# Cross-attention kernel: layer-0 value rows taken by PE transpose, setup loads regrouped, head and exp schedule rebalanced, final LayerNorm affine moved to VectorE

A Trainium2 kernel in raw Bass, reviewed for correctness before it was run.

## The reference

~~~python
import numpy as np
import jax
import jax.numpy as jnp
def _softmax(x, axis=-1):
    return jax.nn.softmax(x, axis=axis)
def _gelu(x):
    return jax.nn.gelu(x, approximate=True)
def _silu(x):
    return jax.nn.silu(x)
def _sigmoid(x):
    return jax.nn.sigmoid(x)
def _layernorm(x, axis=-1, eps=1e-05):
    m = jnp.mean(x, axis=axis, keepdims=True)
    v = jnp.var(x, axis=axis, keepdims=True)
    return (x - m) / jnp.sqrt(v + eps)
def _scatter_add(tgt, idx, src, axis=0):
    return tgt.at[idx].add(src)
def _segment_sum(src, seg, n):
    return jax.ops.segment_sum(src, seg, n)
kernel_name = 'mk_xattn_seq_d2_seqx_r4_a64215'
def setup_inputs(seed: int=0):
    np.random.seed(seed)
    _w = jnp.asarray
    def _rec_inputs():
        import jax
        import jax.numpy as jnp
        _rk = jax.random.key(seed)
        x = -0.000125 + 0.9999 * jax.random.normal(jax.random.fold_in(_rk, 1), (4, 1024, 256), jnp.float32)
        _lenS = 1024 - jax.random.randint(jax.random.fold_in(_rk, 7), (4,), 0, max(1, 1024 // 4) + 1, jnp.int32)
        _lenS2 = 77 - jax.random.randint(jax.random.fold_in(_rk, 8), (4,), 0, max(1, 77 // 4) + 1, jnp.int32)
        _ctx_1024P = jax.random.normal(jax.random.fold_in(_rk, 11), (4, 16, 256), jnp.float32)
        _ctx_1024c = jax.random.dirichlet(jax.random.fold_in(_rk, 511), 0.3 * jnp.ones((16,), jnp.float32), (4, 77))
        _ctx_1024t = jnp.einsum('bsk,bkd->bsd', _ctx_1024c, _ctx_1024P)
        _ctx_1024t = _ctx_1024t * jax.lax.rsqrt(jnp.mean(jnp.square(_ctx_1024t)) + 1e-12) * 0.953939
        ctx_1024 = -1.52775e-05 + 0.999936 * (_ctx_1024t + 0.3 * jax.random.normal(jax.random.fold_in(_rk, 611), (4, 77, 256), jnp.float32))
        fside_Bx16xSxS2_0 = -1.47943e-05 + 1.00017 * jax.random.normal(jax.random.fold_in(_rk, 12), (4, 16, 1024, 77), jnp.float32)
        return (x, ctx_1024, fside_Bx16xSxS2_0)
    x, ctx_1024, fside_Bx16xSxS2_0 = _rec_inputs()
    def _L0_xattn_setup():
        import jax, jax.numpy as jnp
        import numpy as np
        B, N, D = (16, 512, 256)
        def _linear_params(key, d, scale):
            kw, kb = jax.random.split(key)
            W = jax.random.uniform(kw, (d, d), jnp.float32, -scale, scale)
            b = jax.random.uniform(kb, (d,), jnp.float32, -scale, scale)
            return (W, b)
        key = jax.random.key(seed)
        ks = jax.random.split(key, 9)
        scale = 1.0 / np.sqrt(D)
        x1 = jax.random.normal(ks[0], (B, N, D), jnp.float32)
        x2 = jax.random.normal(ks[1], (B, N, D), jnp.float32)
        Wq, bq = _linear_params(ks[2], D, scale)
        Wk, bk = _linear_params(ks[3], D, scale)
        Wv, bv = _linear_params(ks[4], D, scale)
        W1, b1 = _linear_params(ks[5], D, scale)
        W2, b2 = _linear_params(ks[6], D, scale)
        W3, b3 = _linear_params(ks[7], D, scale)
        gamma = jax.random.normal(ks[8], (1,), jnp.float32) * 0.1
        return {'x1': x1, 'x2': x2, 'Wq': Wq, 'bq': bq, 'Wk': Wk, 'bk': bk, 'Wv': Wv, 'bv': bv, 'W1': W1, 'b1': b1, 'W2': W2, 'b2': b2, 'W3': W3, 'b3': b3, 'gamma': gamma}
    _L0_xattn_all = _L0_xattn_setup()
    _L0_xattn_in = {k: v for k, v in _L0_xattn_all.items() if k in ('Wq', 'bq', 'Wk', 'bk', 'Wv', 'bv', 'W1', 'b1', 'W2', 'b2', 'W3', 'b3', 'gamma')}
    del _L0_xattn_all
    def _L1_xattn_setup():
        import jax, jax.numpy as jnp
        import numpy as np
        N_HEADS = 16
        D_MODEL = 256
        D_K = 64
        D_V = 64
        LN_EPS = 1e-06
        key = jax.random.key(seed)
        ks = jax.random.split(key, 16)
        B, L, D = (4, 128, D_MODEL)
        s = 1.0 / np.sqrt(D)
        return {'q': jax.random.normal(ks[0], (B, L, D), jnp.float32), 'k': jax.random.normal(ks[1], (B, L, D), jnp.float32), 'v': jax.random.normal(ks[2], (B, L, D), jnp.float32), 'bias': jax.random.normal(ks[3], (B, N_HEADS, L, L), jnp.float32), 'graph_attn_bias': jax.random.normal(ks[4], (B, N_HEADS, L, L), jnp.float32), 'wq': jax.random.normal(ks[5], (D, N_HEADS * D_K), jnp.float32) * s, 'bq': jnp.zeros((N_HEADS * D_K,), jnp.float32), 'wk': jax.random.normal(ks[6], (D, N_HEADS * D_K), jnp.float32) * s, 'bk': jnp.zeros((N_HEADS * D_K,), jnp.float32), 'wv': jax.random.normal(ks[7], (D, N_HEADS * D_V), jnp.float32) * s, 'bv': jnp.zeros((N_HEADS * D_V,), jnp.float32), 'wo': jax.random.normal(ks[8], (N_HEADS * D_V, D), jnp.float32) * s, 'bo': jnp.zeros((D,), jnp.float32), 'ln_g': jnp.ones((D,), jnp.float32), 'ln_b': jnp.zeros((D,), jnp.float32)}
    _L1_xattn_all = _L1_xattn_setup()
    _L1_xattn_in = {k: v for k, v in _L1_xattn_all.items() if k in ('wq', 'bq', 'wk', 'bk', 'wv', 'bv', 'wo', 'bo', 'ln_g', 'ln_b')}
    del _L1_xattn_all
    return {'x': x, 'ctx_1024': ctx_1024, 'fside_Bx16xSxS2_0': fside_Bx16xSxS2_0, 'L0_xattn_Wq': _L0_xattn_in['Wq'], 'L0_xattn_bq': _L0_xattn_in['bq'], 'L0_xattn_Wk': _L0_xattn_in['Wk'], 'L0_xattn_bk': _L0_xattn_in['bk'], 'L0_xattn_Wv': _L0_xattn_in['Wv'], 'L0_xattn_bv': _L0_xattn_in['bv'], 'L0_xattn_W1': _L0_xattn_in['W1'], 'L0_xattn_b1': _L0_xattn_in['b1'], 'L0_xattn_W2': _L0_xattn_in['W2'], 'L0_xattn_b2': _L0_xattn_in['b2'], 'L0_xattn_W3': _L0_xattn_in['W3'], 'L0_xattn_b3': _L0_xattn_in['b3'], 'L0_xattn_gamma': _L0_xattn_in['gamma'], 'L1_xattn_wq': _L1_xattn_in['wq'], 'L1_xattn_bq': _L1_xattn_in['bq'], 'L1_xattn_wk': _L1_xattn_in['wk'], 'L1_xattn_bk': _L1_xattn_in['bk'], 'L1_xattn_wv': _L1_xattn_in['wv'], 'L1_xattn_bv': _L1_xattn_in['bv'], 'L1_xattn_wo': _L1_xattn_in['wo'], 'L1_xattn_bo': _L1_xattn_in['bo'], 'L1_xattn_ln_g': _L1_xattn_in['ln_g'], 'L1_xattn_ln_b': _L1_xattn_in['ln_b']}
def reference(x, ctx_1024, fside_Bx16xSxS2_0, L0_xattn_Wq, L0_xattn_bq, L0_xattn_Wk, L0_xattn_bk, L0_xattn_Wv, L0_xattn_bv, L0_xattn_W1, L0_xattn_b1, L0_xattn_W2, L0_xattn_b2, L0_xattn_W3, L0_xattn_b3, L0_xattn_gamma, L1_xattn_wq, L1_xattn_bq, L1_xattn_wk, L1_xattn_bk, L1_xattn_wv, L1_xattn_bv, L1_xattn_wo, L1_xattn_bo, L1_xattn_ln_g, L1_xattn_ln_b):
    import jax
    import jax.numpy as jnp
    def _L0_xattn_ref(x1, x2, Wq, bq, Wk, bk, Wv, bv, W1, b1, W2, b2, W3, b3, gamma):
        import jax, jax.numpy as jnp
        import numpy as np
        B, N, D = (16, 512, 256)
        def _linear_params(key, d, scale):
            kw, kb = jax.random.split(key)
            W = jax.random.uniform(kw, (d, d), jnp.float32, -scale, scale)
            b = jax.random.uniform(kb, (d,), jnp.float32, -scale, scale)
            return (W, b)
        q = jnp.einsum('bnd,ed->bne', x1, Wq) + bq
        k = jnp.einsum('bnd,ed->bne', x2, Wk) + bk
        v = jnp.einsum('bnd,ed->bne', x2, Wv) + bv
        energy = jnp.einsum('bik,bjk->bij', q, k)
        attn = jax.nn.softmax(energy, axis=-1)
        out = jnp.einsum('bij,bjk->bik', attn, v)
        s = jnp.einsum('bnd,ed->bne', out, W1) + b1 + jnp.einsum('bnd,ed->bne', out, W2) + b2 + jnp.einsum('bnd,ed->bne', out, W3) + b3
        out = out * jax.nn.sigmoid(s)
        return gamma * out + x1
    def _L1_xattn_ref(q, k, v, bias, graph_attn_bias, wq, bq, wk, bk, wv, bv, wo, bo, ln_g, ln_b):
        import jax, jax.numpy as jnp
        import numpy as np
        N_HEADS = 16
        D_MODEL = 256
        D_K = 64
        D_V = 64
        LN_EPS = 1e-06
        B, Lq, D = q.shape
        H, dk, dv = (N_HEADS, D_K, D_V)
        residual = q
        qh = (q @ wq + bq).reshape(B, Lq, H, dk).transpose(0, 2, 1, 3)
        kh = (k @ wk + bk).reshape(B, k.shape[1], H, dk).transpose(0, 2, 1, 3)
        vh = (v @ wv + bv).reshape(B, v.shape[1], H, dv).transpose(0, 2, 1, 3)
        scores = jnp.einsum('bhqd,bhkd->bhqk', qh / np.sqrt(dk).astype(qh.dtype), kh)
        scores = scores + bias + graph_attn_bias
        weights = jax.nn.softmax(scores, axis=-1)
        ctx = jnp.einsum('bhqk,bhkd->bhqd', weights, vh)
        ctx = ctx.transpose(0, 2, 1, 3).reshape(B, Lq, H * dv)
        out = ctx @ wo + bo + residual
        mu = jnp.mean(out, axis=-1, keepdims=True)
        var = jnp.var(out, axis=-1, keepdims=True)
        out = (out - mu) * jax.lax.rsqrt(var + LN_EPS) * ln_g + ln_b
        return out
    x = _L0_xattn_ref(x, ctx_1024, L0_xattn_Wq, L0_xattn_bq, L0_xattn_Wk, L0_xattn_bk, L0_xattn_Wv, L0_xattn_bv, L0_xattn_W1, L0_xattn_b1, L0_xattn_W2, L0_xattn_b2, L0_xattn_W3, L0_xattn_b3, L0_xattn_gamma)
    x = _L1_xattn_ref(x, ctx_1024, ctx_1024, fside_Bx16xSxS2_0, fside_Bx16xSxS2_0, L1_xattn_wq, L1_xattn_bq, L1_xattn_wk, L1_xattn_bk, L1_xattn_wv, L1_xattn_bv, L1_xattn_wo, L1_xattn_bo, L1_xattn_ln_g, L1_xattn_ln_b)
    return x
_drawn_inputs = setup_inputs
def setup_inputs(seed=0):
    import zlib
    import numpy as np
    out = dict(_drawn_inputs(seed))
    spreads = {'L1_xattn_bq': (0.0, 0.1),
     'L1_xattn_bk': (0.0, 2.0),
     'L1_xattn_bv': (0.0, 0.1),
     'L1_xattn_bo': (0.0, 0.1),
     'L1_xattn_ln_g': (1.0, 0.2),
     'L1_xattn_ln_b': (0.0, 0.1)}
    factors = {'L0_xattn_Wq': 4.978,
     'L0_xattn_bq': 8.0,
     'L0_xattn_Wk': 4.965,
     'L0_xattn_bk': 200.0,
     'L0_xattn_Wv': 4.23,
     'L0_xattn_bv': 26.144,
     'L0_xattn_W1': 8.0,
     'L0_xattn_b1': 200.0,
     'L0_xattn_W2': 8.0,
     'L0_xattn_b2': 200.0,
     'L0_xattn_W3': 8.0,
     'L0_xattn_b3': 200.0}
    for name, (base, spread) in spreads.items():
        noise = np.random.default_rng([zlib.crc32(name.encode()), seed]).standard_normal(out[name].shape)
        drawn = base * np.exp(spread * noise) if base else spread * noise
        out[name] = jnp.asarray(drawn.astype(out[name].dtype))
    for name, factor in factors.items():
        out[name] = (out[name] * factor).astype(out[name].dtype)
    return out
~~~

## The kernel before

This version passed the check below.

Parts that the change does not touch are left out, as marked.

~~~python
from contextlib import ExitStack
import concourse.bass as bass
from concourse import mybir
F32 = mybir.dt.float32
F32R = mybir.dt.float32r
ALU = mybir.AluOpType
ACT = mybir.ActivationFunctionType
AX = mybir.AxisListType
P = 128
NB, SEQ, D = 4, 1024, 256
KEYS, HEADS, DK = 77, 16, 64
DC = D // P
TILES = SEQ // P
GROUP = 4
GROUPS = TILES // GROUP
X_PIECES = [(0, 4), (4, 7), (7, 8)]
PAIRS = HEADS // 2
HK = HEADS * KEYS
HKP = -(-HK // P) * P
CH = HKP // P
PW = 2 * KEYS
AK = NB * KEYS
BANK = 512
SCORE_PAIRS = [(0, 3), (3, 6), (6, 8)]
SCORE_COLS = [(a * PW, b * PW) for a, b in SCORE_PAIRS]
PT_FILLS = [(0, 4), (4, 8), (8, 10)]
PT_BANK = [0, 1, 0]
HALVES = [(0, HEADS // 2), (HEADS // 2, HEADS)]
SLOTS = 4
YSLOTS = 4
VSTRIDE = P + PW
VWIDTH = P + PAIRS * VSTRIDE
SCALE = DK ** -0.5
EPS = 1e-6
VO_FILLS = CH // 2
L0_EARLY = 4
X1T_AFTER = {4: [0], 5: [1, 2], 6: [3, 4], 7: [5]}
X1T_LATE = [6, 7]
EXP7_SPLIT = [8, 10, 11, 12]
assert SCALE == 0.125 and CH == PT_FILLS[-1][1]
C_BK0, C_BV0, C_BQ0, C_BQ1, C_BK1, C_BV1 = 0, 2, 4, 6, 14, 22
NCOLS = 30
R_BV0, R_B1, R_B2, R_B3, R_LNG, R_LNB = range(6)
def build(nc, x, xT, cT, fside, wq0, wk0T, wv0T, w1T, w2T, w3T, wqT, wk, wv, wo, cols, rows, bo, gamma, ident_in, out, rb_dram):
    x_v = x.rearrange("(b t p) d -> p b t d", b=NB, t=TILES)
    xT_v = xT.rearrange("(c p) n -> p c n", p=P)
    f_v = fside.rearrange("(t p) n -> p t n", p=P)
    out_v = out.rearrange("(t p) n -> p t n", p=P)
    with ExitStack() as ctx:
        def sb(name, shape, dt=F32):
            return ctx.enter_context(nc.sbuf_tensor(name, shape, dt))
        def sem(name):
            return ctx.enter_context(nc.semaphore(name))
# ... lines 54 to 56 left out
        vh_all = sb("vh_all", [P, PAIRS, AK])
        bq_blk = sb("bq_blk", [P, PAIRS * HEADS])
        rb_all = sb("rb_all", [HEADS, AK])
        m_all = sb("m_all", [P, DC, (NB - 1) * KEYS + P])
# ... lines 61 to 101 left out
        fs_slots = fs[:, :].rearrange("p (s n) -> p s n", s=SLOTS)
        wk_sb = fs_slots[:, 0:DC, 0:HEADS * DK]
        wv_sb = fs_slots[:, DC:2 * DC, 0:HEADS * DK]
        w123 = xrow[:, 0:3 * DC * D].rearrange("p (w n) -> p w n", w=3)
        wsum = attn[:, 0:DC * D]
        wk_hi, wk_lo = (t[:, :, 0:HEADS * DK] for t in (g_hi, g_lo))
        wv_hi, wv_lo = (t[:, 0:DC * HEADS * DK // D, :].rearrange("p (c k) n -> p c (k n)", c=DC) for t in (vo_hi, vo_lo))
        cT_hi, cT_lo = (t[:, :, :].rearrange("p i n -> p (i n)")[:, 0:DC * AK].rearrange("p (c n) -> p c n", c=DC) for t in (aT_hi, aT_lo))
        wk0_sb = work[:, 0:DC * D].rearrange("p (c n) -> p c n", c=DC)
        wv0_sb = work[:, DC * D:2 * DC * D].rearrange("p (c n) -> p c n", c=DC)
        wq0_sb = work[:, 2 * DC * D:3 * DC * D].rearrange("p (c n) -> p c n", c=DC)
        vvs_raw = [work[0:KEYS, 3 * DC * D:3 * DC * D + BANK], work[0:KEYS, 0:BANK]]
        kT0 = blk_v[:, 0:DC * AK].rearrange("p (c n) -> p c n", c=DC)
        vT0 = blk_v[:, DC * AK:2 * DC * AK].rearrange("p (c n) -> p c n", c=DC)
        cT_sb = rb1[:, 0:DC * AK].rearrange("p (c n) -> p c n", c=DC)
        bias_rows = blk_k[:, 0:4 * D].rearrange("p (r d) -> p r d", r=4)
        bq0_rep = rb1[:, DC * AK:DC * AK + DC * P].rearrange("p (c n) -> p c n", c=DC)
        ps = [ctx.enter_context(nc.psum_tensor(f"bank{i}", [P, BANK], F32)) for i in range(8)]
        S_BANK, T_BANK, O_BANK, E_BANK, X_BANK = ps[0:3], ps[3:5], ps[5], ps[6], ps[7]
        L0_BANK = [E_BANK, X_BANK]
        VO_BANK = [E_BANK, X_BANK]
        GATE_BANK = [E_BANK, X_BANK, S_BANK[1], S_BANK[2]]
        X1T_BANK = [T_BANK[1], O_BANK, S_BANK[0]]
        NG, NX = len(GATE_BANK), len(X1T_BANK)
        X1T_IN_S0 = max(i for i in range(TILES) if i % NX == 2)
        ld_ctx, ld_wk0, ld_wv0, ld_wq0, ld_wk, ld_wv = (sem(f"ld_{n}") for n in ("ctx", "wk0", "wv0", "wq0", "wk", "wv"))
        ld_w123, ld_cols, ld_vec, ld_w1 = (sem(f"ld_{n}") for n in ("w123", "cols", "vec", "w1"))
        f_loaded = [sem(f"f_loaded{i}") for i in range(SLOTS)]
        xT_loaded = sem("xT_loaded")
        x_loaded = [sem(f"x_loaded{g}") for g in range(len(X_PIECES))]
        out_stored = [sem(f"out_stored{i}") for i in range(YSLOTS)]
        consts_set, wsum_ready, su_filled, su_act, su_dve = (sem(n) for n in ("consts_set", "wsum_ready", "su_filled", "su_act", "su_dve"))
        cT_hi_ready, cT_lo_ready, w_hi_ready, w_lo_ready = (sem(n) for n in ("cT_hi_ready", "cT_lo_ready", "w_hi_ready", "w_lo_ready"))
        vvs_hi_ready, vvs_lo_ready, pads_set, bq_ready = (sem(n) for n in ("vvs_hi_ready", "vvs_lo_ready", "pads_set", "bq_ready"))
        vvs_chain, pool_chain, rb_stored, rb_loaded = (sem(n) for n in ("vvs_chain", "pool_chain", "rb_stored", "rb_loaded"))
        energy_filled, g_filled, attnT_filled = (sem(n) for n in ("energy_filled", "g_filled", "attnT_filled"))
        l0_filled, x1T_filled, vo_filled = (sem(n) for n in ("l0_filled", "x1T_filled", "vo_filled"))
        scores_filled, pT_filled, out_filled = (sem(n) for n in ("scores_filled", "pT_filled", "out_filled"))
        blk_k_ready, g_hi_ready, exp0_done, aT_hi_ready = (sem(n) for n in ("blk_k_ready", "g_hi_ready", "exp0_done", "aT_hi_ready"))
        tanh_ready, x1T_hi_ready, vo_hi_ready, pT_hi_ready, exp_done = (sem(n) for n in ("tanh_ready", "x1T_hi_ready", "vo_hi_ready", "pT_hi_ready", "exp_done"))
        blk_v_ready, e_biased, negmax0_ready, rsum0_ready, g_lo_ready = (sem(n) for n in ("blk_v_ready", "e_biased", "negmax0_ready", "rsum0_ready", "g_lo_ready"))
        aT_lo_ready, gated, x1T_lo_ready, vo_lo_ready = (sem(n) for n in ("aT_lo_ready", "gated", "x1T_lo_ready", "vo_lo_ready"))
        s_biased, negmax_ready, rsum_ready, pT_lo_ready = (sem(n) for n in ("s_biased", "negmax_ready", "rsum_ready", "pT_lo_ready"))
# ... lines 145 to 149 left out
        SETUP = ([("kT0", i, "act") for i in range(DC)] + [("vT0", i, "dve") for i in range(DC)]
# ... lines 151 to 153 left out
        N_SETUP = len(SETUP)
        FILL_OF = {(what, n): i for i, (what, n, _) in enumerate(SETUP)}
        VVS_DONE, KH_DONE = FILL_OF["vvs", NB - 1] + 1, FILL_OF["kh", PAIRS - 1] + 1
        N_PADS_EARLY, N_PADS = 7, 10
# ... lines 158 to 162 left out
        def _(sp):
# ... lines 164 to 171 left out
            def load_rb(b):
                sp.dma_start(rb1[:, :], rb_dram[bass.ds(b, 1), :].rearrange("b n -> (b n)").partition_broadcast(P)).then_inc(rb_loaded, 16)
            def store(b, s):
                sp.wait_ge(y_final, b * TILES + s + 1)
                sp.dma_start(out_v[:, bass.ds(b * TILES + s, 1), :].rearrange("p t n -> p (t n)"),
                             y[:, s % YSLOTS, :]).then_inc(out_stored[s % YSLOTS], 16)
            def batch(b, first, last):
                if not first:
                    store(b - 1, 5)
# ... lines 181 to 185 left out
                for s in range(TILES):
# ... lines 187 to 206 left out
                    if s == 6 and not last:
                        sp.wait_ge(y_summed, b * TILES + 4)
                        load_x(b + 1, 0)
            sp.dma_start(cT_sb, cT.rearrange("(c p) n -> p c n", p=P)).then_inc(ld_ctx, 16)
            sp.dma_start(wk0_sb, wk0T.rearrange("(c p) n -> p c n", p=P)).then_inc(ld_wk0, 16)
            sp.dma_start(wv0_sb, wv0T.rearrange("(c p) n -> p c n", p=P)).then_inc(ld_wv0, 16)
            sp.dma_start(wq0_sb, wq0.rearrange("(c p) n -> p c n", p=P)).then_inc(ld_wq0, 16)
            for i, w in enumerate((w1T, w2T, w3T)):
                sp.dma_start(w123[:, i, :].rearrange("p (c n) -> p c n", c=DC), w.rearrange("(c p) n -> p c n", p=P)).then_inc(ld_w123, 16)
            sp.dma_start(wk_sb, wk.rearrange("(c p) n -> p c n", p=P)).then_inc(ld_wk, 16)
            sp.dma_start(wv_sb, wv.rearrange("(c p) n -> p c n", p=P)).then_inc(ld_wv, 16)
            load_xT(0)
            sp.dma_start(wqT_sb[:, :, :], wqT.rearrange("(c p) n -> p c n", p=P)).then_inc(ld_w1, 16)
            sp.dma_start(wo_sb[:, :, :], wo.rearrange("(c p) n -> p c n", p=P)).then_inc(ld_w1, 16)
            sp.wait_ge(wsum_ready, 2)
            load_x(0, 0)
# ... lines 223 to 227 left out
            sp.wait_ge(*evacuated(FILL_OF["rb1", 0]))
            sp.dma_start(rb_dram.rearrange("b (h n) -> h b n", h=HEADS), rb_all[:, :].rearrange("h (b n) -> h b n", b=NB)).then_inc(rb_stored, 16)
            sp.wait_ge(rb_stored, 16)
            sp.wait_ge(su_filled, N_SETUP)
# ... lines 232 to 238 left out
            for i in range(YSLOTS):
                sp.wait_ge(out_stored[i], 16 * NB * TILES // YSLOTS)
        @block.tensor
        def _(pe):
            mm = nc.tensor.matmul
            def three_pass(dst, a_hi, a_lo, b_hi, b_lo, start, stop):
                mm(dst, a_hi, b_hi, start=start, stop=False)
                mm(dst, a_hi, b_lo, start=False, stop=False)
                return mm(dst, a_lo, b_hi, start=False, stop=stop)
            def setup():
                pe.wait_ge(ld_ctx, 16)
                loads = {"kT0": (ld_wk0, 16), "vT0": (ld_wv0, 16), "m": (ld_wq0, 16), "kh": (w_lo_ready, 1), "vh": (w_lo_ready, 2)}
                for i, (what, n, _) in enumerate(SETUP):
# ... lines 252 to 261 left out
                        pe.wait_ge(consts_set, 1)
                    if what == "rb1":
                        pe.wait_ge(bq_ready, 1)
                        pe.wait_ge(*evacuated(FILL_OF["kh", PAIRS - 1]))
                        for pr in range(PAIRS):
                            ins = mm(dst[0:HEADS, 0:AK], bq_blk[:, pr * HEADS:(pr + 1) * HEADS], kh_all[:, pr, :], start=pr == 0, stop=pr == PAIRS - 1)
                        ins.then_inc(su_filled, 1)
                        continue
                    if what == "vvs" and n == 0:
                        pe.wait_ge(*evacuated(FILL_OF["vT0", DC - 1]))
                        pe.wait_ge(wsum_ready, 2)
                    for c in range(DC):
                        first, last = c == 0, c == DC - 1
                        if what == "kT0":
                            ins = mm(dst[:, 0:AK], wk0_sb[:, c, n * P:(n + 1) * P], cT_sb[:, c, :], start=first, stop=last)
                        elif what == "vT0":
                            ins = mm(dst[:, 0:AK], wv0_sb[:, c, n * P:(n + 1) * P], cT_sb[:, c, :], start=first, stop=last)
                        elif what == "kh":
                            ins = three_pass(dst[:, 0:AK], wk_hi[:, c, n * P:(n + 1) * P], wk_lo[:, c, n * P:(n + 1) * P],
                                             cT_hi[:, c, :], cT_lo[:, c, :], first, last)
                        elif what == "vh":
                            ins = three_pass(dst[:, 0:AK], wv_hi[:, c, n * P:(n + 1) * P], wv_lo[:, c, n * P:(n + 1) * P],
                                             cT_hi[:, c, :], cT_lo[:, c, :], first, last)
                        elif what == "m":
                            ins = mm(dst[:, 0:AK], wq0_sb[:, c, n * P:(n + 1) * P], kT0[:, c, :], start=first, stop=last)
                        elif what == "rb0":
                            ins = mm(dst[:, 0:AK], bq0_rep[:, c, :], kT0[:, c, :], start=first, stop=last)
                        elif what == "vvs":
                            ins = mm(dst[0:KEYS, 0:D], cT_sb[:, c, n * KEYS:(n + 1) * KEYS], wv0_sb[:, c, :], start=first, stop=last)
                    if what == "vvs":
                        for c in range(DC):
                            ins = mm(dst[0:KEYS, D:2 * D], vT0[:, c, n * KEYS:(n + 1) * KEYS], wsum[:, c * D:(c + 1) * D],
                                     start=c == 0, stop=c == DC - 1)
                    ins.then_inc(su_filled, 1)
            def energy(b, g, prev):
                if prev:
                    pe.wait_ge(vo_lo_ready, b * VO_FILLS)
                for i in range(GROUP):
                    for c in range(DC):
                        ins = mm(L0_BANK[g][:, i * P:(i + 1) * P], xT_sb[:, c, (g * GROUP + i) * P:(g * GROUP + i + 1) * P],
                                 m_all[:, c, bass.ds(b * KEYS, P)], start=c == 0, stop=c == DC - 1)
                ins.then_inc(energy_filled, 1)
            def g_fill(b, n, prev):
# ... lines 305 to 314 left out
            def attnT(b, g):
# ... lines 316 to 319 left out
                ins.then_inc(attnT_filled, 1)
            def l0_out(b, i):
                if i % GROUP == 0:
                    pe.wait_ge(aT_lo_ready, b * GROUPS + i // GROUP + 1)
# ... lines 324 to 377 left out
            def pT(b, s, k, prev=True):
# ... lines 379 to 385 left out
                elif prev or s > 0:
                    pe.wait_ge(pT_lo_ready, at - (0 if k == 0 else 1))
                c0, c1 = PT_FILLS[k]
                for c in range(c0, c1):
# ... lines 390 to 403 left out
            def head(b, prev, cur):
# ... lines 405 to 415 left out
                if prev:
                    pT(b - 1, 6, 2)
                    pv(b - 1, 6, 0)
                if cur:
                    attnT(b, 0)
                if cur:
                    for n in range(3, 6):
                        g_fill(b, n, prev)
                    attnT(b, 1)
                if prev:
                    pv(b - 1, 6, 1)
                    pv(b - 1, 6, 2)
                    pT(b - 1, 7, 0)
                if cur:
                    l0_out(b, 0)
                    l0_out(b, 1)
                if prev:
                    pT(b - 1, 7, 1)
                    pT(b - 1, 7, 2)
                if cur:
                    l0_out(b, 2)
                if prev:
                    pv(b - 1, 7, 0)
                if cur:
                    l0_out(b, 3)
                if prev:
                    pv(b - 1, 7, 1)
                    pv(b - 1, 7, 2)
                if cur:
                    for i in range(L0_EARLY, TILES):
                        l0_out(b, i)
                        for j in X1T_AFTER[i]:
                            x1T(b, j, prev)
                    vo_fill(b, 0, prev)
# ... lines 450 to 477 left out
            pe.wait_ge(pads_set, N_PADS)
            pe.wait_ge(ld_w1, 32)
            batch(0, False)
            with pe.Fori(1, NB) as b:
                batch(b, True)
            head(NB, True, False)
        @block.scalar
        def _(act):
            copy = nc.scalar.copy
            act.dma_start(cols_sb[:, :], cols).then_inc(ld_cols, 16)
            act.dma_start(small[:, 0:1], gamma.partition_broadcast(P)).then_inc(ld_vec, 16)
            act.dma_start(bias_rows, rows[R_BV0:R_B3 + 1, :].partition_broadcast(P)).then_inc(ld_vec, 16)
            act.dma_start(ident[:, :], ident_in).then_inc(ld_vec, 16)
            act.dma_start(bo_sb[:, :], bo).then_inc(ld_vec, 16)
            act.dma_start(ln_gb[:, :, :], rows[R_LNG:R_LNB + 1, :].partition_broadcast(P)).then_inc(ld_vec, 16)
            def setup():
                act.wait_ge(ld_cols, 16)
                for c in range(DC):
                    ins = copy(bq0_rep[:, c, :], cols_sb[:, C_BQ0 + c:C_BQ0 + c + 1].broadcast_to([P, P]))
                ins.then_inc(consts_set, 1)
                act.wait_ge(pads_set, N_PADS_EARLY)
                for i, (what, n, who) in enumerate(SETUP):
                    src = ps[i % 8][:, 0:AK]
                    if what == "vvs":
                        act.wait_ge(*evacuated(i))
                        copy(vvs_hi[0:KEYS, n * BANK:(n + 1) * BANK], vvs_raw[n % 2]).then_inc(vvs_hi_ready, 1)
                        continue
                    if who != "act":
                        if what == "rb0":
                            copy(cT_hi, cT_sb).then_inc(cT_hi_ready, 1)
                            act.wait_ge(ld_wk, 16)
                            copy(wk_hi, wk_sb).then_inc(w_hi_ready, 1)
# ... lines 510 to 551 left out
            def exp(b, s, h0, h1):
                if h0 == 0:
                    act.wait_ge(negmax_ready, b * TILES + s + 1)
                for h in range(h0, h1):
                    e = f_slot(s, h * KEYS, (h + 1) * KEYS)
                    ins = nc.scalar.activation(e, e, ACT.Exp, bias=negmax[:, s % 2, h:h + 1], accum_out=sums[:, s % 2, h:h + 1])
                    if h + 1 in (HALVES[0][1], HALVES[1][1]):
                        ins.then_inc(exp_done, 1)
            def head(b, prev, cur):
                if prev and cur:
                    exp(b - 1, 7, 0, 8)
# ... lines 563 to 605 left out
            def batch(b, prev):
                head(b, prev, True)
                for s in range(TILES):
                    if s == 0:
                        vo_split(b, 1)
                        exp(b, 0, 0, 12)
                        vo_split(b, 2)
                        exp(b, 0, 12, HEADS)
                        vo_split(b, 3)
                        exp(b, 1, 0, 3)
                        vo_split(b, 4)
                        continue
                    if s == 1:
                        continue
                    parts = [3, 4, 6, 8, HEADS] if s == 2 else [0, 1, 4, 6, HEADS]
                    for k in range(3):
                        exp(b, s - 1, *parts[k:k + 2])
                        pT_split(b, s - 2, k)
                    exp(b, s - 1, *parts[3:])
            setup()
            act.wait_ge(vvs_lo_ready, NB)
            act.wait_ge(pads_set, N_PADS)
            batch(0, False)
            with act.Fori(1, NB) as b:
# ... lines 630 to 632 left out
        def _(dve):
            v = nc.vector
            def setup():
                dve.wait_ge(ld_cols, 16)
                v.tensor_scalar(bk8[:, :], cols_sb[:, C_BK1:C_BK1 + PAIRS], SCALE, None, ALU.mult).then_inc(wsum_ready, 1)
                dve.wait_ge(pads_set, 1)
                v.tensor_copy(bq_blk[0:DK, 0:P:HEADS + 2], cols_sb[0:DK, C_BQ1:C_BQ1 + PAIRS])
                v.tensor_copy(bq_blk[DK:P, 1:P:HEADS + 2], cols_sb[DK:P, C_BQ1:C_BQ1 + PAIRS]).then_inc(bq_ready, 1)
                for i, (what, n, who) in enumerate(SETUP):
                    if who != "dve":
                        continue
                    if what == "rb0":
                        sums_of_weights()
                        dve.wait_ge(cT_hi_ready, 1)
                        v.tensor_tensor(cT_lo, cT_sb, cT_hi, ALU.subtract).then_inc(cT_lo_ready, 1)
                    src = ps[i % 8][:, 0:AK]
                    dve.wait_ge(su_filled, i + 1)
                    if what == "vT0":
                        ins = v.tensor_scalar(vT0[:, n, :], src, cols_sb[:, C_BV0 + n:C_BV0 + n + 1], None, ALU.add)
                    elif what == "vh":
                        ins = v.tensor_scalar(vh_all[:, n, :], src, cols_sb[:, C_BV1 + n:C_BV1 + n + 1], None, ALU.add)
                    elif what == "rb0":
                        ins = v.tensor_copy(rb0[:, :], src)
                    elif what == "rb1":
                        ins = v.tensor_scalar(rb_all[:, :], ps[i % 8][0:HEADS, 0:AK], 0.5, None, ALU.mult)
                    else:
                        if n >= 2:
                            dve.wait_ge(vvs_lo_ready, n - 1)
                        v.scalar_tensor_tensor(out=vvs_raw[n % 2][:, 0:D], in0=ps[i % 8][0:KEYS, 0:D], scalar=small[0:KEYS, 0:1],
                                               in1=bias_rows[0:KEYS, 0, :], op0=ALU.mult, op1=ALU.add).then_inc(vvs_chain, 1)
                        v.tensor_tensor(vvs_raw[n % 2][:, D:2 * D], ps[i % 8][0:KEYS, D:2 * D], bias_rows[0:KEYS, 1, :],
                                        ALU.add).then_inc(su_dve, 1)
                        if n:
                            vvs_split(n - 1)
                        if n == NB - 1:
                            vvs_split(n)
                        continue
                    ins.then_inc(su_dve, 1)
            def sums_of_weights():
                dve.wait_ge(ld_w123, 48)
                v.tensor_tensor(wsum, w123[:, 0, :], w123[:, 1, :], ALU.add).then_inc(vvs_chain, 1)
                dve.wait_ge(vvs_chain, 1)
                v.tensor_tensor(wsum, wsum, w123[:, 2, :], ALU.add).then_inc(wsum_ready, 1)
                dve.wait_ge(ld_vec, 80)
                v.tensor_scalar(small[:, 0:1], small[:, 0:1], 0.5, None, ALU.mult).then_inc(vvs_chain, 1)
                v.tensor_tensor(bias_rows[:, 1, :], bias_rows[:, 1, :], bias_rows[:, 2, :], ALU.add).then_inc(vvs_chain, 1)
                dve.wait_ge(vvs_chain, 3)
                v.tensor_tensor(bias_rows[:, 1, :], bias_rows[:, 1, :], bias_rows[:, 3, :], ALU.add).then_inc(vvs_chain, 1)
                v.tensor_scalar(bias_rows[:, 0, :], bias_rows[:, 0, :], small[:, 0:1], None, ALU.mult).then_inc(vvs_chain, 1)
                dve.wait_ge(vvs_chain, 5)
                dve.wait_ge(pads_set, N_PADS_EARLY)
            def vvs_split(n):
                dve.wait_ge(vvs_hi_ready, n + 1)
                v.tensor_tensor(vvs_lo[0:KEYS, n * BANK:(n + 1) * BANK], vvs_raw[n % 2],
                                vvs_hi[0:KEYS, n * BANK:(n + 1) * BANK], ALU.subtract).then_inc(vvs_lo_ready, 1)
            def blk_k_copy(b, prev):
                if prev:
                    dve.wait_ge(g_filled, 6 * b)
                view = blk_k[:, :].rearrange("p (r n) -> p r n", r=PAIRS)
                v.tensor_copy(view[0:DK, :, 0:KEYS], kh_all[0:DK, :, bass.ds(b * KEYS, KEYS)])
                v.tensor_copy(view[DK:P, :, KEYS:PW], kh_all[DK:P, :, bass.ds(b * KEYS, KEYS)]).then_inc(blk_k_ready, 1)
            def blk_v_copy(b, prev):
                if prev:
                    dve.wait_ge(vo_filled, b * VO_FILLS)
                view = blk_v[:, P:].rearrange("p (r n) -> p r n", r=PAIRS)
                v.tensor_copy(view[0:DK, :, 0:KEYS], vh_all[0:DK, :, bass.ds(b * KEYS, KEYS)])
                v.tensor_copy(view[DK:P, :, KEYS:PW], vh_all[DK:P, :, bass.ds(b * KEYS, KEYS)]).then_inc(blk_v_ready, 1)
            def energy(b, g):
                e = attn[:, g * GROUP * P:(g + 1) * GROUP * P].rearrange("p (i n) -> p i n", i=GROUP)[:, :, 0:KEYS]
                dve.wait_ge(energy_filled, b * GROUPS + g + 1)
                v.tensor_tensor(e, L0_BANK[g][:, :].rearrange("p (i n) -> p i n", i=GROUP)[:, :, 0:KEYS],
                                rb0[:, bass.ds(b * KEYS, KEYS)].unsqueeze(1).broadcast_to([P, GROUP, KEYS]), ALU.add).then_inc(e_biased, 1)
                dve.wait_ge(e_biased, b * GROUPS + g + 1)
                v.tensor_reduce(negmax0[:, g * GROUP:(g + 1) * GROUP], e, AX.X, ALU.max, negate=True).then_inc(negmax0_ready, 1)
# ... lines 707 to 719 left out
            def gate(b, i, prev):
# ... lines 721 to 723 left out
                v.scalar_tensor_tensor(out=o_sb[:, i % 2, :], in0=th[:, i % 2, :], scalar=1.0, in1=GATE_BANK[i % NG][:, 0:D],
                                       op0=ALU.add, op1=ALU.mult).then_inc(gated, 1)
            def x1T_split(b, i):
                dve.wait_ge(x1T_hi_ready, b * TILES + i + 1)
# ... lines 728 to 732 left out
            def s_bias(b, s, k):
# ... lines 734 to 737 left out
                v.scalar_tensor_tensor(out=f_slot(s, a, e), in0=f_slot(s, a, e), scalar=2.0, in1=S_BANK[k][:, 0:e - a],
                                       op0=ALU.mult, op1=ALU.add).then_inc(s_biased, 1)
            def s_max(b, s):
                dve.wait_ge(s_biased, 3 * (b * TILES + s + 1))
# ... lines 742 to 752 left out
            def ln_stats(b, s, may_be_first):
                t = b * TILES + s
                if not (may_be_first and s < YSLOTS):
                    dve.wait_ge(out_stored[s % YSLOTS], 16 * (TILES // YSLOTS) * b + 16 * (s // YSLOTS))
                dve.wait_ge(out_filled, t + 1)
                yt = y[:, s % YSLOTS, :]
                v.tensor_tensor(yt, O_BANK[:, 0:D], xrow[:, s * D:(s + 1) * D], ALU.add).then_inc(y_summed, 1)
                dve.wait_ge(y_summed, t + 1)
                v.bn_stats(stats[:, :], yt).then_inc(y_stats, 1)
                dve.wait_ge(ld_vec, 80)
                dve.wait_ge(y_stats, t + 1)
                v.bn_aggr(meanvar[:, s % YSLOTS, :], stats[:, :]).then_inc(y_meanvar, 1)
                dve.wait_ge(y_meanvar, t + 1)
                v.tensor_scalar(var_eps[:, s % YSLOTS:s % YSLOTS + 1], meanvar[:, s % YSLOTS, 1:2], EPS, None, ALU.add).then_inc(var_ready, 1)
            def ln_norm(b, s):
                yt = y[:, s % YSLOTS, :]
                dve.wait_ge(rstd_ready, b * TILES + s + 1)
                v.tensor_scalar(yt, yt, meanvar[:, s % YSLOTS, 0:1], rstd[:, s % YSLOTS:s % YSLOTS + 1],
                                ALU.subtract, ALU.mult).then_inc(y_normed, 1)
            def head(b, prev, cur):
                if cur:
                    blk_k_copy(b, prev)
                    energy(b, 0)
                    energy(b, 1)
                if prev:
                    pT_split(b - 1, 6, 0)
                if cur:
                    rsum0_of(b, 0)
                if prev:
                    recip(b - 1, 7, 0)
                    pT_split(b - 1, 6, 1)
                if cur:
                    for n in range(3):
                        g_split(b, n)
# ... lines 787 to 810 left out
                if prev:
                    ln_stats(b - 1, 7, False)
                if cur:
                    for i in range(L0_EARLY, TILES):
                        gate(b, i, prev)
                        for j in X1T_AFTER[i]:
                            x1T_split(b, j)
                    vo_split(b, 0)
                    x1T_split(b, X1T_LATE[0])
                    if prev:
                        ln_norm(b - 1, 7)
                    x1T_split(b, X1T_LATE[1])
                elif prev:
                    ln_norm(b - 1, 7)
            def batch(b, prev):
                head(b, prev, True)
                for s in range(TILES):
                    if s < 2:
                        if s == 0:
                            for k in range(3):
                                s_bias(b, 0, k)
                            s_max(b, 0)
                            vo_split(b, 1)
                        else:
                            s_bias(b, 1, 0)
                            s_bias(b, 1, 1)
# ... lines 837 to 865 left out
        def _(pool):
            g_ = nc.gpsimd
            def f_bias(b, s):
                pool.wait_ge(f_loaded[s % SLOTS], 16 * ((TILES // SLOTS) * b + s // SLOTS + 1))
                if s == 0:
                    pool.wait_ge(rb_loaded, 16 * (b + 1))
                g_.tensor_tensor(f_slot(s), f_slot(s), rb1[:, :], ALU.add).then_inc(f_biased, 1)
            def normalise(b, s, half):
                h0, h1 = HALVES[half]
                pool.wait_ge(rsum_ready, 2 * (b * TILES + s) + half + 1)
                p = f_slot(s, h0 * KEYS, h1 * KEYS).rearrange("p (h n) -> p h n", n=KEYS)
                g_.tensor_tensor(p, p, rsum[:, s % 2, h0:h1].unsqueeze(2).broadcast_to([P, h1 - h0, KEYS]), ALU.mult).then_inc(probs_ready, 1)
            def normalise0(b, g):
                pool.wait_ge(rsum0_ready, b * GROUPS + g + 1)
                e = attn[:, g * GROUP * P:(g + 1) * GROUP * P].rearrange("p (i n) -> p i n", i=GROUP)[:, :, 0:KEYS]
                g_.tensor_tensor(e, e, rsum0[:, g * GROUP:(g + 1) * GROUP].unsqueeze(2).broadcast_to([P, GROUP, KEYS]),
                                 ALU.mult).then_inc(attn_ready, 1)
            def x1(b, i):
                for g, (t0, _) in enumerate(X_PIECES):
# ... lines 885 to 887 left out
                xt = xrow[:, i * D:(i + 1) * D]
                g_.tensor_tensor(xt, xt, o_sb[:, i % 2, :], ALU.add).then_inc(x1_ready, 1)
            def rstd_of(b, s):
                pool.wait_ge(var_ready, b * TILES + s + 1)
                j = s % YSLOTS
                g_.tensor_tensor(rstd[:, j:j + 1], var_eps[:, j:j + 1], small[:, 1:2], ALU.pow).then_inc(rstd_ready, 1)
            def ln_affine(b, s):
                yt = y[:, s % YSLOTS, :]
                pool.wait_ge(y_normed, b * TILES + s + 1)
                g_.tensor_tensor(yt, yt, ln_gb[:, 0, :], ALU.mult).then_inc(y_scaled, 1)
                pool.wait_ge(y_scaled, b * TILES + s + 1)
                g_.tensor_tensor(yt, yt, ln_gb[:, 1, :], ALU.add).then_inc(y_final, 1)
            def head(b, prev, cur):
                if prev:
# ... lines 902 to 911 left out
                if prev:
                    normalise(b - 1, 7, 1)
                    ln_affine(b - 1, 5)
                    rstd_of(b - 1, 6)
                if cur:
                    for i in range(TILES):
                        x1(b, i)
                        if i == 1 and prev:
                            ln_affine(b - 1, 6)
                        if i == 4 and prev:
                            rstd_of(b - 1, 7)
                else:
                    ln_affine(b - 1, 6)
                    rstd_of(b - 1, 7)
                    ln_affine(b - 1, 7)
            def batch(b, prev):
                head(b, prev, True)
                for s in range(TILES):
                    if s > 2:
                        rstd_of(b, s - 3)
                    if s + 1 < TILES:
                        f_bias(b, s + 1)
                    if s == 0 and prev:
                        ln_affine(b - 1, 7)
                    if s > 2:
                        ln_affine(b, s - 3)
                    if 0 < s < TILES - 1:
                        normalise(b, s - 1, 0)
                        normalise(b, s - 1, 1)
            g_.memset(bq_blk[:, :], 0.0).then_inc(pads_set, 1)
            g_.memset(small[:, 1:2], -0.5).then_inc(pads_set, 1)
            g_.memset(sel_h0[:, :], 0.0).then_inc(pool_chain, 1)
            pool.wait_ge(pool_chain, 1)
            g_.memset(sel_h0[:, 0:KEYS], 1.0).then_inc(pads_set, 1)
            g_.memset(vvs_hi[:, :].bitcast(F32), 0.0).then_inc(pads_set, 1)
            g_.memset(vvs_lo[:, :].bitcast(F32), 0.0).then_inc(pads_set, 1)
# ... lines 948 to 953 left out
            pool.wait_ge(vvs_lo_ready, NB)
            g_.memset(blk_k[:, :], 0.0).then_inc(pads_set, 1)
            g_.memset(attn[:, :].rearrange("p (i n) -> p i n", i=TILES)[:, :, KEYS:], 0.0).then_inc(pads_set, 1)
            g_.memset(blk_v[:, :], 0.0).then_inc(pads_set, 1)
            batch(0, False)
# ... lines 959 to 961 left out
_OUT = (NB, SEQ, D)
def kernel(**inputs):
    import numpy as np
    import concourse.bacc as bacc
    from concourse.bass_utils import run_bass_kernel_spmd
    a = {k: np.asarray(v) for k, v in inputs.items()}
    l0 = {k[9:]: v for k, v in a.items() if k.startswith("L0_xattn_")}
    l1 = {k[9:]: v for k, v in a.items() if k.startswith("L1_xattn_")}
    x = a["x"].reshape(NB * SEQ, D)
    chunks = [v.reshape(-1, P).T for v in (l0["bk"], l0["bv"], l0["bq"], l1["bq"], l1["bk"], l1["bv"])]
    arrays = {
        "x": x, "xT": x.T, "cT": a["ctx_1024"].reshape(AK, D).T,
        "fside": a["fside_Bx16xSxS2_0"].transpose(0, 2, 1, 3).reshape(NB * SEQ, HK),
        "wq0": l0["Wq"], "wk0T": l0["Wk"].T, "wv0T": l0["Wv"].T,
        "w1T": l0["W1"].T, "w2T": l0["W2"].T, "w3T": l0["W3"].T,
        "wqT": l1["wq"].T, "wk": l1["wk"], "wv": l1["wv"], "wo": l1["wo"],
        "cols": np.concatenate(chunks, axis=1),
        "rows": np.stack([l0["bv"], l0["b1"], l0["b2"], l0["b3"], l1["ln_g"], l1["ln_b"]]),
        "bo": l1["bo"].reshape(1, D), "gamma": l0["gamma"].reshape(1), "ident_in": np.eye(P, dtype=np.float32),
    }
    arrays = {f"in_{k}": np.ascontiguousarray(v) for k, v in arrays.items()}
    nc = bacc.Bacc("TRN2", target_bir_lowering=False, num_devices=1)
    args = [nc.dram_tensor(k, v.shape, mybir.dt.from_np(v.dtype), kind="ExternalInput").ap() for k, v in arrays.items()]
    args.append(nc.dram_tensor("out_0", (NB * SEQ, D), F32, kind="ExternalOutput").ap())
    build(nc, *args, nc.dram_tensor("rb_rows", (NB, HK), F32, kind="Internal").ap())
    r = run_bass_kernel_spmd(nc, [arrays], core_ids=[0])
    return r.results[0]["out_0"].reshape(_OUT)
~~~

## The change

The setup no longer recomputes the layer-0 value projection in row form. It transposes the already biased `vT0` on the PE, so the broadcast `bv` row and its scaling disappear, and the identity gets its own early load and semaphore. `l0_out(b, 2)` and one `x1T` tile move within the head, and the exp pieces are cut differently between the `pT_split` calls. On the last tile of the last batch, VectorE applies the LayerNorm gain and bias itself, which shortens the tail.

~~~diff
--- before.py
+++ after.py
@@ -33,15 +33,15 @@
 SCALE = DK ** -0.5
 EPS = 1e-6
 VO_FILLS = CH // 2
 L0_EARLY = 4
-X1T_AFTER = {4: [0], 5: [1, 2], 6: [3, 4], 7: [5]}
+X1T_AFTER = {4: [0], 5: [1, 2], 6: [3], 7: [4, 5]}
 X1T_LATE = [6, 7]
 EXP7_SPLIT = [8, 10, 11, 12]
 assert SCALE == 0.125 and CH == PT_FILLS[-1][1]
 C_BK0, C_BV0, C_BQ0, C_BQ1, C_BK1, C_BV1 = 0, 2, 4, 6, 14, 22
 NCOLS = 30
-R_BV0, R_B1, R_B2, R_B3, R_LNG, R_LNB = range(6)
+R_B1, R_B2, R_B3, R_LNG, R_LNB = range(5)
 def build(nc, x, xT, cT, fside, wq0, wk0T, wv0T, w1T, w2T, w3T, wqT, wk, wv, wo, cols, rows, bo, gamma, ident_in, out, rb_dram):
     x_v = x.rearrange("(b t p) d -> p b t d", b=NB, t=TILES)
     xT_v = xT.rearrange("(c p) n -> p c n", p=P)
     f_v = fside.rearrange("(t p) n -> p t n", p=P)
@@ -113,9 +113,9 @@
         vvs_raw = [work[0:KEYS, 3 * DC * D:3 * DC * D + BANK], work[0:KEYS, 0:BANK]]
         kT0 = blk_v[:, 0:DC * AK].rearrange("p (c n) -> p c n", c=DC)
         vT0 = blk_v[:, DC * AK:2 * DC * AK].rearrange("p (c n) -> p c n", c=DC)
         cT_sb = rb1[:, 0:DC * AK].rearrange("p (c n) -> p c n", c=DC)
-        bias_rows = blk_k[:, 0:4 * D].rearrange("p (r d) -> p r d", r=4)
+        bias_rows = blk_k[:, 0:3 * D].rearrange("p (r d) -> p r d", r=3)
         bq0_rep = rb1[:, DC * AK:DC * AK + DC * P].rearrange("p (c n) -> p c n", c=DC)
         ps = [ctx.enter_context(nc.psum_tensor(f"bank{i}", [P, BANK], F32)) for i in range(8)]
         S_BANK, T_BANK, O_BANK, E_BANK, X_BANK = ps[0:3], ps[3:5], ps[5], ps[6], ps[7]
         L0_BANK = [E_BANK, X_BANK]
@@ -124,9 +124,9 @@
         X1T_BANK = [T_BANK[1], O_BANK, S_BANK[0]]
         NG, NX = len(GATE_BANK), len(X1T_BANK)
         X1T_IN_S0 = max(i for i in range(TILES) if i % NX == 2)
         ld_ctx, ld_wk0, ld_wv0, ld_wq0, ld_wk, ld_wv = (sem(f"ld_{n}") for n in ("ctx", "wk0", "wv0", "wq0", "wk", "wv"))
-        ld_w123, ld_cols, ld_vec, ld_w1 = (sem(f"ld_{n}") for n in ("w123", "cols", "vec", "w1"))
+        ld_w123, ld_cols, ld_ident, ld_vec, ld_w1 = (sem(f"ld_{n}") for n in ("w123", "cols", "ident", "vec", "w1"))
         f_loaded = [sem(f"f_loaded{i}") for i in range(SLOTS)]
         xT_loaded = sem("xT_loaded")
         x_loaded = [sem(f"x_loaded{g}") for g in range(len(X_PIECES))]
         out_stored = [sem(f"out_stored{i}") for i in range(YSLOTS)]
@@ -267,8 +267,9 @@
                             ins = mm(dst[0:HEADS, 0:AK], bq_blk[:, pr * HEADS:(pr + 1) * HEADS], kh_all[:, pr, :], start=pr == 0, stop=pr == PAIRS - 1)
                         ins.then_inc(su_filled, 1)
                         continue
                     if what == "vvs" and n == 0:
+                        pe.wait_ge(ld_ident, 16)
                         pe.wait_ge(*evacuated(FILL_OF["vT0", DC - 1]))
                         pe.wait_ge(wsum_ready, 2)
                     for c in range(DC):
                         first, last = c == 0, c == DC - 1
@@ -286,9 +287,9 @@
                             ins = mm(dst[:, 0:AK], wq0_sb[:, c, n * P:(n + 1) * P], kT0[:, c, :], start=first, stop=last)
                         elif what == "rb0":
                             ins = mm(dst[:, 0:AK], bq0_rep[:, c, :], kT0[:, c, :], start=first, stop=last)
                         elif what == "vvs":
-                            ins = mm(dst[0:KEYS, 0:D], cT_sb[:, c, n * KEYS:(n + 1) * KEYS], wv0_sb[:, c, :], start=first, stop=last)
+                            ins = nc.tensor.transpose(dst[0:KEYS, c * P:(c + 1) * P], vT0[:, c, n * KEYS:(n + 1) * KEYS], ident[:, :])
                     if what == "vvs":
                         for c in range(DC):
                             ins = mm(dst[0:KEYS, D:2 * D], vT0[:, c, n * KEYS:(n + 1) * KEYS], wsum[:, c * D:(c + 1) * D],
                                      start=c == 0, stop=c == DC - 1)
@@ -428,14 +429,12 @@
                     pT(b - 1, 7, 0)
                 if cur:
                     l0_out(b, 0)
                     l0_out(b, 1)
+                    l0_out(b, 2)
                 if prev:
                     pT(b - 1, 7, 1)
                     pT(b - 1, 7, 2)
-                if cur:
-                    l0_out(b, 2)
-                if prev:
                     pv(b - 1, 7, 0)
                 if cur:
                     l0_out(b, 3)
                 if prev:
@@ -484,11 +483,11 @@
         @block.scalar
         def _(act):
             copy = nc.scalar.copy
             act.dma_start(cols_sb[:, :], cols).then_inc(ld_cols, 16)
+            act.dma_start(ident[:, :], ident_in).then_inc(ld_ident, 16)
             act.dma_start(small[:, 0:1], gamma.partition_broadcast(P)).then_inc(ld_vec, 16)
-            act.dma_start(bias_rows, rows[R_BV0:R_B3 + 1, :].partition_broadcast(P)).then_inc(ld_vec, 16)
-            act.dma_start(ident[:, :], ident_in).then_inc(ld_vec, 16)
+            act.dma_start(bias_rows, rows[R_B1:R_B3 + 1, :].partition_broadcast(P)).then_inc(ld_vec, 16)
             act.dma_start(bo_sb[:, :], bo).then_inc(ld_vec, 16)
             act.dma_start(ln_gb[:, :, :], rows[R_LNG:R_LNB + 1, :].partition_broadcast(P)).then_inc(ld_vec, 16)
             def setup():
                 act.wait_ge(ld_cols, 16)
@@ -616,9 +615,9 @@
                         vo_split(b, 4)
                         continue
                     if s == 1:
                         continue
-                    parts = [3, 4, 6, 8, HEADS] if s == 2 else [0, 1, 4, 6, HEADS]
+                    parts = [3, 4, 6, 8, HEADS] if s == 2 else [0, 2, 5, 8, HEADS]
                     for k in range(3):
                         exp(b, s - 1, *parts[k:k + 2])
                         pT_split(b, s - 2, k)
                     exp(b, s - 1, *parts[3:])
@@ -657,11 +656,10 @@
                         ins = v.tensor_scalar(rb_all[:, :], ps[i % 8][0:HEADS, 0:AK], 0.5, None, ALU.mult)
                     else:
                         if n >= 2:
                             dve.wait_ge(vvs_lo_ready, n - 1)
-                        v.scalar_tensor_tensor(out=vvs_raw[n % 2][:, 0:D], in0=ps[i % 8][0:KEYS, 0:D], scalar=small[0:KEYS, 0:1],
-                                               in1=bias_rows[0:KEYS, 0, :], op0=ALU.mult, op1=ALU.add).then_inc(vvs_chain, 1)
-                        v.tensor_tensor(vvs_raw[n % 2][:, D:2 * D], ps[i % 8][0:KEYS, D:2 * D], bias_rows[0:KEYS, 1, :],
+                        v.tensor_scalar(vvs_raw[n % 2][:, 0:D], ps[i % 8][0:KEYS, 0:D], small[0:KEYS, 0:1], None, ALU.mult).then_inc(vvs_chain, 1)
+                        v.tensor_tensor(vvs_raw[n % 2][:, D:2 * D], ps[i % 8][0:KEYS, D:2 * D], bias_rows[0:KEYS, 0, :],
                                         ALU.add).then_inc(su_dve, 1)
                         if n:
                             vvs_split(n - 1)
                         if n == NB - 1:
@@ -672,15 +670,14 @@
                 dve.wait_ge(ld_w123, 48)
                 v.tensor_tensor(wsum, w123[:, 0, :], w123[:, 1, :], ALU.add).then_inc(vvs_chain, 1)
                 dve.wait_ge(vvs_chain, 1)
                 v.tensor_tensor(wsum, wsum, w123[:, 2, :], ALU.add).then_inc(wsum_ready, 1)
-                dve.wait_ge(ld_vec, 80)
+                dve.wait_ge(ld_vec, 64)
                 v.tensor_scalar(small[:, 0:1], small[:, 0:1], 0.5, None, ALU.mult).then_inc(vvs_chain, 1)
-                v.tensor_tensor(bias_rows[:, 1, :], bias_rows[:, 1, :], bias_rows[:, 2, :], ALU.add).then_inc(vvs_chain, 1)
+                v.tensor_tensor(bias_rows[:, 0, :], bias_rows[:, 0, :], bias_rows[:, 1, :], ALU.add).then_inc(vvs_chain, 1)
                 dve.wait_ge(vvs_chain, 3)
-                v.tensor_tensor(bias_rows[:, 1, :], bias_rows[:, 1, :], bias_rows[:, 3, :], ALU.add).then_inc(vvs_chain, 1)
-                v.tensor_scalar(bias_rows[:, 0, :], bias_rows[:, 0, :], small[:, 0:1], None, ALU.mult).then_inc(vvs_chain, 1)
-                dve.wait_ge(vvs_chain, 5)
+                v.tensor_tensor(bias_rows[:, 0, :], bias_rows[:, 0, :], bias_rows[:, 2, :], ALU.add).then_inc(vvs_chain, 1)
+                dve.wait_ge(vvs_chain, 4)
                 dve.wait_ge(pads_set, N_PADS_EARLY)
             def vvs_split(n):
                 dve.wait_ge(vvs_hi_ready, n + 1)
                 v.tensor_tensor(vvs_lo[0:KEYS, n * BANK:(n + 1) * BANK], vvs_raw[n % 2],
@@ -758,9 +755,9 @@
                 yt = y[:, s % YSLOTS, :]
                 v.tensor_tensor(yt, O_BANK[:, 0:D], xrow[:, s * D:(s + 1) * D], ALU.add).then_inc(y_summed, 1)
                 dve.wait_ge(y_summed, t + 1)
                 v.bn_stats(stats[:, :], yt).then_inc(y_stats, 1)
-                dve.wait_ge(ld_vec, 80)
+                dve.wait_ge(ld_vec, 64)
                 dve.wait_ge(y_stats, t + 1)
                 v.bn_aggr(meanvar[:, s % YSLOTS, :], stats[:, :]).then_inc(y_meanvar, 1)
                 dve.wait_ge(y_meanvar, t + 1)
                 v.tensor_scalar(var_eps[:, s % YSLOTS:s % YSLOTS + 1], meanvar[:, s % YSLOTS, 1:2], EPS, None, ALU.add).then_inc(var_ready, 1)
@@ -768,8 +765,14 @@
                 yt = y[:, s % YSLOTS, :]
                 dve.wait_ge(rstd_ready, b * TILES + s + 1)
                 v.tensor_scalar(yt, yt, meanvar[:, s % YSLOTS, 0:1], rstd[:, s % YSLOTS:s % YSLOTS + 1],
                                 ALU.subtract, ALU.mult).then_inc(y_normed, 1)
+            def ln_affine_last(b):
+                yt = y[:, (TILES - 1) % YSLOTS, :]
+                dve.wait_ge(y_normed, (b + 1) * TILES)
+                v.tensor_tensor(yt, yt, ln_gb[:, 0, :], ALU.mult).then_inc(y_scaled, 1)
+                dve.wait_ge(y_scaled, (b + 1) * TILES)
+                v.tensor_tensor(yt, yt, ln_gb[:, 1, :], ALU.add).then_inc(y_final, 1)
             def head(b, prev, cur):
                 if cur:
                     blk_k_copy(b, prev)
                     energy(b, 0)
@@ -821,8 +824,9 @@
                         ln_norm(b - 1, 7)
                     x1T_split(b, X1T_LATE[1])
                 elif prev:
                     ln_norm(b - 1, 7)
+                    ln_affine_last(b - 1)
             def batch(b, prev):
                 head(b, prev, True)
                 for s in range(TILES):
                     if s < 2:
@@ -922,9 +926,8 @@
                             rstd_of(b - 1, 7)
                 else:
                     ln_affine(b - 1, 6)
                     rstd_of(b - 1, 7)
-                    ln_affine(b - 1, 7)
             def batch(b, prev):
                 head(b, prev, True)
                 for s in range(TILES):
                     if s > 2:
@@ -975,9 +978,9 @@
         "wq0": l0["Wq"], "wk0T": l0["Wk"].T, "wv0T": l0["Wv"].T,
         "w1T": l0["W1"].T, "w2T": l0["W2"].T, "w3T": l0["W3"].T,
         "wqT": l1["wq"].T, "wk": l1["wk"], "wv": l1["wv"], "wo": l1["wo"],
         "cols": np.concatenate(chunks, axis=1),
-        "rows": np.stack([l0["bv"], l0["b1"], l0["b2"], l0["b3"], l1["ln_g"], l1["ln_b"]]),
+        "rows": np.stack([l0["b1"], l0["b2"], l0["b3"], l1["ln_g"], l1["ln_b"]]),
         "bo": l1["bo"].reshape(1, D), "gamma": l0["gamma"].reshape(1), "ident_in": np.eye(P, dtype=np.float32),
     }
     arrays = {f"in_{k}": np.ascontiguousarray(v) for k, v in arrays.items()}
     nc = bacc.Bacc("TRN2", target_bir_lowering=False, num_devices=1)
~~~

## The check

The check is the build for the chip, then a run in the instruction-level simulator with its race detector on. The run must end, and the outputs must be finite and agree with the reference within bounds. The ways it can end:

A. it passes
B. a data race: two accesses to the same memory (SBUF, PSUM or DRAM) that nothing orders, a PSUM bank conflict among them
C. a semaphore race: a wait that different increments can meet, or an increment or clear that is not ordered with a wait and can change what the wait sees
D. deadlock or hang: instructions wait on each other for ever, whether the build finds the cycle, the simulator stops, or the run times out
E. NaN or inf turns up in an output or on the way
F. wrong values: finite, but they differ from the reference by more than the check allows
G. a read of memory that was never written or still holds another tile's data, or an access out of bounds
H. the build refuses the kernel: no space, an operand or instruction that the hardware rules do not allow, or a check of the builder such as low-precision accumulation
I. the chip stops the program with an error

## The review, before the run

**Value rows by transpose.** `vT0[:, c, n * KEYS:(n + 1) * KEYS]` is [128, 77] and `ident` is [128, 128], so the output is [77, 128] at columns `c * P`. That matches the old layout of `dst[0:KEYS, 0:D]`.
- `vT0` lives in `blk_v`, which takes a plain `memset` with no bitcast, so it is evidently F32. `ident` is loaded from float32 on a queue that cannot cast. Input, identity and PSUM therefore share a dtype.
- `vT0` already holds `+ bv` from `cols_sb[:, C_BV0 + n...]`. Multiplying by `small` (gamma/2) gives (v + bv)·gamma/2, the same value as before.
- PE waits `ld_ident` 16 and `evacuated(FILL_OF["vT0", DC - 1])` before the first transpose. Later transposes on PE follow in program order.
- Each start clears written bits over the bank but not data (the Trainium skill, "PSUM — Partial Sum Buffer"). Both transposes finish before the `wsum` group opens in columns 256 to 511, so that group accumulates only onto itself. The old code also had two groups in sequence there.
- `su_filled` is still incremented by the last `wsum` matmul, after both transposes.

**Setup counts.**
- `ld_vec` now has gamma, bias rows, bo and ln_gb: 4 × 16 = 64. Both visible waits say 64. A stale 80 in an unseen line would hang.
- `vvs_chain` reaches 1 (wsum), 2 (small), 3 (first bias add) and 4 (second). The waits at 1, 3 and 4 match.
- `rows` has five rows, `R_B1:R_B3 + 1` is three, and `bias_rows` is [P, 3, D]. LNG and LNB are 3 and 4, matching the stack.
- The later memsets of `blk_k` and `blk_v` wait `vvs_lo_ready` NB, after the last readers of `bias_rows` and `vT0`.

**Two engines on `y_scaled` and `y_final`.** This is the new semaphore pattern.
- Pool now makes 31 increments of each, and `ln_affine_last(3)` makes the 32nd.
- In the last head Pool runs `ln_affine(b - 1, 6)` and then `rstd_of(b - 1, 7)`. DVE reaches its increments only after `ln_norm` waits `rstd_ready` 32.
- Pool itself waited `y_scaled` 31 before that. Its `y_final` 31 precedes the pow in the same in-order stream. So SP's wait for 31 cannot be met by DVE's increment, and 32 needs it.
- `y_normed` totals 32 = (3 + 1) × 8, so the DVE wait is reachable. The in-place multiply and add each wait on their predecessor.
- The loop batches still use Pool for tile 7 at `s == 0`, so nothing is done twice.

**exp pieces.** [0, 2, 5, 8, 16] covers every head once. `exp_done` is incremented at h + 1 = 8 in the third piece and at 16 in the last, still two per tile. `negmax_ready` is still awaited in the piece with `h0 == 0`, and no new wait appears.

**x1T order.** PE runs l0_out 6, x1T 3, l0_out 7, x1T 4, x1T 5. DVE follows the same dictionary. Banks rotate T1, O, S0: tile 4 needs tile 1's split, and tile 5 needs tile 2's. Both come earlier on DVE. l0_out 7 needs gate 3, also earlier.

**Least trusted place: `l0_out(b, 2)` before `pT(b - 1, 7, 1)`.** It writes `GATE_BANK[2]`, which is `S_BANK[1]`. The last score read there, `s_bias(b - 1, 7, 1)`, precedes the head on DVE. `g_fill` may share the bank, but all six fills and `attnT(b, 1)` precede it on PE. A cycle would need the split of fill 4 to sit behind `pT_split(b - 1, 7, 1)` on ACT or DVE. Those lines are not shown, but PE's order makes that unlikely. `l0_filled` still counts tiles in order.

Numerics are unchanged apart from rounding.

Chances: A 80%, B 4%, C 4%, D 6%, E 1%, F 2%, G 1%, H 2%, I 0%.

Forecast: A

## The result

The version passed the check.

## Why

The run ended with finite, matching outputs, and the race detector accepted the ordering. The printed lines account for most of this.

**Value rows.** `vT0` received `cols_sb[:, C_BV0 + n:C_BV0 + n + 1]` when it was evacuated, so its transpose is already the biased value. Scaling by `small[0:KEYS, 0:1]` gives (v + bv)·gamma/2, equal to the old gamma/2·v + gamma/2·bv up to rounding. Keeping the old bias row as well would have counted `bv` twice. The transposes fill columns 0 to 255 at `c * P`. The `wsum` group opens afterwards in columns 256 to 511 of the same bank and accumulates only onto itself.

**Identity.** It left `ld_vec`, so that semaphore's count no longer includes it. PE's `pe.wait_ge(ld_ident, 16)` stands before the first transpose in setup, and every PE read in the batches follows it in program order. Without that line the first transpose would have had no wait of its own on the identity's load.

**Load count.** Four DMAs remain on `ld_vec`: gamma, bias rows, `bo` and `ln_gb`, or 4 × 16 = 64. Both visible waits ask for 64, the full total. A wait left at 80 would never be met.

**`vvs_chain`.** The increments are the first `wsum` add (1), `small` (2) and the two bias adds (3 and 4). The waits are 1, 3 and 4. PE's `vvs` fill needs `wsum_ready` at 2, and the second increment comes from `sums_of_weights`, which DVE calls at `rb0`. So `rb0` precedes `vvs` in DVE's walk, and no `vvs` increment could have lifted a stale wait for 5. That wait would have hung.

**Final affine.**
- Pool applies it to tiles 0 to 4 in four batches (20), to tiles 5 and 6 in four heads (8), and to tile 7 at `s == 0` of batches 1 to 3 (3). That makes 31 increments of `y_scaled` and 31 of `y_final`.
- DVE adds the 32nd of each and waits for `(b + 1) * TILES`, which is 32 with b = 3.
- DVE's increments come behind `ln_norm(b - 1, 7)`, which waits for `rstd_ready` at 32. Pool's matching `rstd_of` stands after `ln_affine(b - 1, 6)`. Pool's 31 therefore precede DVE's increments.
- Leaving Pool's `ln_affine(b - 1, 7)` in place would have put two engines on the same tile with nothing between them.

**Exp pieces.** `[0, 2, 5, 8, HEADS]` is cut into contiguous slices, so each head is done once. The increment tests `h + 1`, so `exp_done` still rises twice per tile.

**`x1T` and `l0_out` order.** PE and DVE both walk `X1T_AFTER`, so their orders move together. `x1T` 4 and 5 reuse the banks of `x1T` 1 and 2, and `l0_out` 7 reuses the bank of `l0_out` 3. All of these are evacuated earlier on DVE.

**Not settled by the text.** Parts of `l0_out` and `pT`, the body of PE's `x1T`, and the scalar and vector code for the middle of the head, are left out. That moving `l0_out(b, 2)` closes no cycle rests on the passing run. The slips named above were not run.

## On a chip

Nothing shown ran on a chip. The Trainium skill's DMA page says several DMAs in flight on one semaphore make an intermediate count meaningless; the visible `ld_vec` waits ask for the full total, so that hazard does not arise there. How the new orders behave under real engine timing, and whether the rebalancing is any faster, is left open.

## The review in hindsight

The forecast of A was right. The step that carried most weight was the semaphore shared by two engines: "SP's wait for 31 cannot be met by DVE's increment, and 32 needs it." It gave totals for Pool and DVE and then found the order between them in `ln_norm`'s wait for `rstd_ready` 32. Matching totals alone would not have excluded a semaphore race. The counts for `ld_vec` and `vvs_chain` were also worked out line by line.

The review checked that the first transpose waits for `ld_ident` and added that "Later transposes on PE follow in program order." It did not spell out that this reaches beyond setup: the new PE wait stands in setup, ahead of every batch, so it covers later PE reads too.

It named `l0_out(b, 2)` as the least trusted place and left it at "unlikely". With part of that function left out, that was a fair stopping point.

## What to carry to other kernels

When one load is moved off a shared DMA semaphore, recount the total at every wait and find, for each reader of the moved buffer, the wait that now covers it. By the Trainium skill's "DMA: Bandwidth & Descriptors", only the full count of a shared semaphore says that the data has landed.

When the last increment of a counter moves to another engine and some wait asks for less than the total, as SP's wait for 31 does here, equal totals are not enough: find the wait that puts the first engine's increments before the new one. When a bias is folded into an operand upstream, check that the downstream add is gone.
